# A change to a kernel

A Trainium2 kernel in raw Bass. Each change is traced through the code before it is run; then its result is given, and at the end why.

## The inputs

From the reference program:

~~~python
kernel_name = 'mk_xattn_ffn_d4_seqx_r4_7d67ff'
~~~

The reference program's inputs, by name, type and shape:

~~~text
x: float32 [8, 256, 256]
ctx_1024: float32 [8, 256, 256]
mask_BxS2_bk0: bool [8, 256]
L0_xattn_rms_scale: float32 [256]
L0_xattn_q_w: float32 [4, 256, 64]
L0_xattn_kv_w: float32 [2, 1, 256, 64]
L0_xattn_out_w: float32 [4, 64, 256]
L0_ffn_Wg: float32 [256, 8]
L0_ffn_W1: float32 [8, 256, 512]
L0_ffn_b1: float32 [8, 512]
L0_ffn_W2: float32 [8, 512, 256]
L0_ffn_b2: float32 [8, 256]
L1_xattn_Wq: float32 [256, 256]
L1_xattn_bq: float32 [256]
L1_xattn_Wk: float32 [256, 256]
L1_xattn_bk: float32 [256]
L1_xattn_Wv: float32 [256, 256]
L1_xattn_bv: float32 [256]
L1_xattn_Wo: float32 [256, 256]
L1_xattn_bo: float32 [256]
L1_ffn_gate_W: float32 [256, 8]
L1_ffn_gate_b: float32 [8]
L1_ffn_W1: float32 [8, 256, 512]
L1_ffn_b1: float32 [8, 512]
L1_ffn_W2: float32 [8, 512, 256]
L1_ffn_b2: float32 [8, 256]
L1_ffn_ln_gamma: float32 [256]
L1_ffn_ln_beta: float32 [256]
L2_xattn_ig_kernel: float32 [768, 4]
L2_xattn_ig_bias: float32 [4]
L2_xattn_fg_kernel: float32 [768, 4]
L2_xattn_fg_bias: float32 [4]
L2_xattn_outnorm_weight: float32 [4, 64]
L2_ffn_W_r: float32 [256, 256]
L2_ffn_W_k: float32 [256, 256]
L2_ffn_W_v: float32 [256, 256]
L2_ffn_mu_r: float32 [256]
L2_ffn_mu_k: float32 [256]
L3_xattn_Wq: float32 [256, 256]
L3_xattn_bq: float32 [256]
L3_xattn_Wk: float32 [256, 256]
L3_xattn_bk: float32 [256]
L3_xattn_Wv: float32 [256, 256]
L3_xattn_bv: float32 [256]
L3_xattn_Wo: float32 [256, 256]
L3_xattn_bo: float32 [256]
L3_ffn_router_w: float32 [8, 256]
L3_ffn_router_b: float32 [8]
L3_ffn_W: float32 [8, 256, 512]
L3_ffn_V: float32 [8, 256, 512]
L3_ffn_W_out: float32 [8, 512, 256]
~~~

## The kernel

This version passes the check below. Parts that the changes do not touch are left out, as marked.

~~~python
from contextlib import ExitStack
import numpy as np
import concourse.bass as bass
from concourse import mybir
F32 = mybir.dt.float32
BF16 = mybir.dt.bfloat16
I32 = mybir.dt.int32
U32 = mybir.dt.uint32
U8 = mybir.dt.uint8
ALU = mybir.AluOpType
ACT = mybir.ActivationFunctionType
AX = mybir.AxisListType
P = 128
B, S, D = 8, 256, 256
TPB = S // P
NT = B * TPB
DC = D // P
LN_EPS = 1e-5
E, H = 8, 512
HC = H // P
R = 128
# ... lines 22 to 37 left out
    for sem in sems:
# ... lines 39 to 45 left out
    def sem(n):
        made.append(nc.alloc_semaphore(name + n))
        return made[-1]
# ... lines 49 to 85 left out
    def __init__(self, eng, sem, base=0):
        self.eng, self.sem, self.base, self.n = eng, sem, base, 0
# ... lines 88 to 96 left out
def after(eng, sem, count):
    if count > 0:
        eng.wait_ge(sem, count)
def mha_block(nc, G, ctx, sems, took, layer, ctx_t, rt, incoming=None):
# ... lines 101 to 105 left out
    X, PS, name = G.X, G.PS, layer + "_"
    w, vec, w_landed = G.weights["w_" + layer], G.weights["v_" + layer], G.landed[layer]
    sb = lambda n, shape, dt=F32: ctx.enter_context(nc.sbuf_tensor(name + n, shape, dt))
    sem = lambda n: sems(name + n)
# ... lines 110 to 136 left out
    bo_added, added = sem("bo_added"), sem("added")
# ... lines 138 to 150 left out
    def gpsimd_program(pool):
        pool.wait_ge(w_landed, 16 * 2)
        for b in range(B + 3):
# ... lines 154 to 156 left out
            if b < B:
                pair = slice(TPB * b, TPB * (b + 1))
                pool.wait_ge(var_ready, b + 1)
                pool.tensor_tensor(rstd[:, pair], var_eps[:, pair], G.mhalf(TPB), ALU.pow).then_inc(rstd_ready, 1)
                pool.wait_ge(rstd_ready, b + 1)
                after(pool, xT_done, b)
                for i in range(TPB):
                    t = TPB * b + i
                    ins = pool.tensor_scalar(xn[:, i, :], X[:, t, :], moments[:, t, 0:1], rstd[:, t:t + 1],
                                             ALU.subtract, ALU.mult)
                ins.then_inc(xn_ready, 1)
                pool.wait_ge(xn_ready, b + 1)
                x = X[:, TPB * b:TPB * (b + 1), :]
                pool.tensor_tensor(x, x, bo.unsqueeze(1).to_broadcast([P, TPB, D]), ALU.add).then_inc(bo_added, 1)
# ... lines 171 to 234 left out
    def vector_program(vector):
        arrived = [0]
        def arrive(b, part):
            tiles, pair = (TPB * b, TPB * b + 1), slice(TPB * b, TPB * (b + 1))
            after(vector, arrived_s, arrived[0])
            if part < 2:
                if not incoming:
                    return
                if part == 0:
                    vector.wait_ge(incoming.landed[b % 2], 16 * (b // 2 + 1))
                for i, t in enumerate(tiles):
                    ins = vector.scalar_tensor_tensor(out=X[:, t, :], in0=incoming.ring[:, b % 2, i, part, :],
                                                      scalar=incoming.share[:, part, t:t + 1], in1=X[:, t, :],
                                                      op0=ALU.mult, op1=ALU.add)
                if part:
                    ins.then_inc(summed, 1)
                    vector.wait_ge(summed, b + 1)
                    return
            elif part == 2:
                for t in tiles:
                    ins = vector.bn_stats(stats[:, t, :], X[:, t, :])
            elif part == 3:
                for t in tiles:
                    ins = vector.bn_aggr(moments[:, t, :], stats[:, t, :])
            else:
                vector.tensor_scalar(var_eps[:, pair], moments[:, pair, 1], LN_EPS, None, ALU.add).then_inc(var_ready, 1)
                return
            ins.then_inc(arrived_s, 1)
            arrived[0] += 1
        for part in range(5):
            arrive(0, part)
        vector.memset(nmax[:, :, :, :], 0.0).then_inc(zeros_ready, 1)
        vector.memset(vaug[:, :, :, :, :], 1.0).then_inc(ones_ready, 1)
        for part in range(5):
            arrive(1, part)
# ... lines 270 to 280 left out
        def maximum(n):
# ... lines 282 to 286 left out
            vector.tensor_reduce(nmax[:, p, :, at], ps_s[n % 2][:, :].rearrange("p (k s) -> p k s", s=S),
                                 AX.X, ALU.min).then_inc(max_ready, 1)
# ... lines 289 to 303 left out
        def add(b):
            vector.wait_ge(out_done, b + 1)
            vector.wait_ge(bo_added, b + 1)
            x = X[:, TPB * b:TPB * (b + 1), :]
            vector.tensor_tensor(x, ps_q[:, :].rearrange("p (k d) -> p k d", d=D), x, ALU.add).then_inc(added, 1)
        rt.begin(vector)
        values(0)
        for u in range(LAST + PAIRS):
            b, s = divmod(u, PAIRS)
            if s == 0 and b >= 2:
                vector.wait_ge(added, b - 1)
                rt.moments_of(vector, b - 2)
# ... lines 316 to 321 left out
            if b + 2 < B and 1 <= s <= 5:
                arrive(b + 2, s - 1)
# ... lines 324 to 335 left out
        vector.wait_ge(added, B)
    def tensor_program(pe):
# ... lines 338 to 359 left out
        def project_q(b):
            pe.wait_ge(xnT_ready, b + 1)
            if b:
                after(pe, added, b - 2)
# ... lines 364 to 377 left out
        def scores(u):
# ... lines 379 to 388 left out
            for part in range(TPB):
                at = slice(part * P, (part + 1) * P)
# ... lines 391 to 448 left out
        def count_chosen(b):
            pe.wait_ge(k_ready, min(b + 5, B))
            after(pe, added, b + 2)
# ... lines 452 to 456 left out
        def route(b):
            pe.wait_ge(v_ready, min(b + 4, B))
            after(pe, added, b + 1)
# ... lines 460 to 500 left out
TOKENS = B * S
# ... lines 502 to 504 left out
class Dispatch:
    def __init__(self, nc, G, ctx, sems, name, layer, joint, capacity=None):
        sb = lambda n, shape, dt=F32: ctx.enter_context(nc.sbuf_tensor(name + n, shape, dt))
        sem = lambda n: sems(name + n)
        self.G, self.joint, self.capacity = G, joint, capacity
# ... lines 510 to 512 left out
        self.stats, self.moments = sb("stats", [P, NT, 6]), sb("moments", [P, NT, 2])
        self.var_eps, self.rstd = sb("var_eps", [P, NT]), sb("rstd", [P, NT])
        self.xT = sb("xT", [P, 2, DC, S])
        self.logits, self.best = sb("logits", [P, 2, TPB, E]), sb("best", [P, NT, 8])
        self.best_at = sb("best_at", [P, NT, 8], U32)
        self.expert = sb("expert", [P, NT, 2])
        self.chosen = sb("chosen", [P, 2, TPB, 3, E], BF16)
        self.before, self.ones = sb("before", [P, P], BF16), sb("ones", [P, P], BF16)
        self.rank = sb("rank", [P, TPB, self.W, E])
        self.picked = sb("picked", [P, TPB, 2, E])
        self.src = sb("src", [P, NT, ROW])
        self.running = sb("running", [P, self.W, E])
        self.slot = sb("slot", [P, NT, 2])
        self.slots = sb("slots", [P, NT, 2], U32)
# ... lines 527 to 547 left out
        vector.tensor_copy(self.before[:, :], self.G.const("before"))
# ... lines 549 to 552 left out
    def moments_of(self, vector, b):
        for t in (TPB * b, TPB * b + 1):
            ins = vector.bn_stats(self.stats[:, t, :], self.G.X[:, t, :])
        self.chain(vector, ins)
        for t in (TPB * b, TPB * b + 1):
            ins = vector.bn_aggr(self.moments[:, t, :], self.stats[:, t, :])
        self.chain(vector, ins)
        pair = slice(TPB * b, TPB * (b + 1))
        vector.tensor_scalar(self.var_eps[:, pair], self.moments[:, pair, 1], LN_EPS, None,
                             ALU.add).then_inc(self.moments_ready, 1)
    def root(self, pool, b):
        pair = slice(TPB * b, TPB * (b + 1))
        pool.wait_ge(self.moments_ready, b + 1)
        pool.tensor_tensor(self.rstd[:, pair], self.var_eps[:, pair], self.G.mhalf(TPB), ALU.pow).then_inc(self.rstd_ready, 1)
    def normalize(self, eng, b):
        eng.wait_ge(self.rstd_ready, b + 1)
        for t in (TPB * b, TPB * b + 1):
            ins = eng.tensor_scalar(self.src[:, t, 0:D], self.G.X[:, t, :], self.moments[:, t, 0:1],
                                       self.rstd[:, t:t + 1], ALU.subtract, ALU.mult)
        ins.then_inc(self.xn_ready, 1)
# ... lines 573 to 600 left out
    def choose(self, vector, b):
        pair, q = slice(TPB * b, TPB * (b + 1)), b % 2
        vector.wait_ge(self.logits_done, b + 1)
        after(vector, self.counted, b - 1)
        vector.tensor_tensor(self.logits[:, q, :, :], self.small(b, "logits").rearrange("p (t e) -> p t e", e=E),
                             self.bias[:, :].unsqueeze(1).to_broadcast([P, TPB, E]), ALU.add).then_inc(self.logits_read, 1)
# ... lines 607 to 610 left out
        if not self.joint:
            best = self.best[:, pair, :]
            vector.tensor_tensor(self.weight[:, q, :, :], best, best[:, :, 0:1].to_broadcast([P, TPB, E]),
                                 ALU.subtract).then_inc(self.shifted, 1)
# ... lines 615 to 617 left out
        self.chain(vector, vector.tensor_copy(self.expert[:, pair, :], self.best_at[:, pair, 0:2]))
        self.chain(vector, vector.tensor_tensor(self.chosen[:, q, :, 0:2, :],
                                                self.G.const("iota").unsqueeze(1).unsqueeze(1).to_broadcast([P, TPB, 2, E]),
                                                self.expert[:, pair, :].unsqueeze(3).to_broadcast([P, TPB, 2, E]), ALU.is_equal))
# ... lines 622 to 627 left out
    def count(self, pe, b):
        which = slice(2, 3) if self.joint else slice(0, 2)
        of = lambda t: self.chosen[:, b % 2, t, which, :].rearrange("p k e -> p (k e)")
        n = self.W * E
        rank, total = self.small(b, "rank"), self.small(b, "total")
        before, ones = self.before[:, :], self.ones[:, :]
        pe.wait_ge(self.chosen_ready, b + 1)
        after(pe, self.placed, b)
        pe.matmul(rank[:, 0:n], before, of(0), start=True, stop=True)
        pe.matmul(rank[:, n:2 * n], before, of(1), start=True, stop=False)
        pe.matmul(rank[:, n:2 * n], ones, of(0), start=False, stop=True)
        pe.matmul(total, ones, of(0), start=True, stop=False)
        pe.matmul(total, ones, of(1), start=False, stop=True).then_inc(self.counted, 1)
    def place(self, vector, b):
        pair, q = slice(TPB * b, TPB * (b + 1)), b % 2
        flat = lambda t: t.rearrange("p w e -> p (w e)")
        vector.wait_ge(self.counted, b + 1)
        self.chain(vector, vector.tensor_tensor(self.rank[:, :, :, :].rearrange("p t w e -> p t (w e)"),
                                                self.small(b, "rank").rearrange("p (t n) -> p t n", t=TPB),
                                                flat(self.running[:, :, :]).unsqueeze(1).to_broadcast([P, TPB, self.W * E]),
# ... lines 648 to 651 left out
        if self.joint:
            rank = rank.to_broadcast([P, TPB, 2, E])
        self.chain(vector, vector.tensor_tensor(self.picked[:, :, :, :], self.chosen[:, q, :, 0:2, :], rank, ALU.mult))
        self.chain(vector, vector.tensor_reduce(self.slot[:, pair, :], self.picked[:, :, :, :], AX.X, ALU.add))
        if self.joint:
            vector.tensor_copy(self.src[:, pair, TO:TO + 1], self.expert[:, pair, 0:1])
        else:
            second = self.slot[:, pair, 1:2]
            vector.tensor_scalar(self.src[:, pair, TO:TO + 1], second, 2.0, 1.0, ALU.mult, ALU.add)
            self.chain(vector, vector.tensor_scalar(second, second, 2.0, None, ALU.mult))
            vector.wait_ge(self.weighed, b + 1)
            self.chain(vector, vector.tensor_reduce(self.total[:, :], self.weight[:, q, :, :], AX.X, ALU.add))
            self.chain(vector, vector.reciprocal(self.total[:, :], self.total[:, :]))
            vector.tensor_tensor(self.src[:, pair, SHARE:SHARE + 2], self.weight[:, q, :, 0:2], bcast(self.total[:, :], 2), ALU.mult)
        vector.tensor_copy(self.slots[:, pair, :], self.slot[:, pair, :]).then_inc(self.placed, 1)
# ... lines 667 to 674 left out
    def all_scattered(self):
        return 16 * NT * 2
# ... lines 677 to 679 left out
    def bound(self, vector):
        chain = lambda ins: self.chain(vector, ins)
        region = self.G.const("region").unsqueeze(1).to_broadcast([P, self.W, E])
# ... lines 683 to 685 left out
        chain(vector.tensor_tensor(tiles, self.running[:, :, :], region, ALU.subtract))
# ... lines 687 to 696 left out
        chain(vector.tensor_tensor(first, first, tiles, ALU.subtract))
        chain(vector.scalar_tensor_tensor(out=tiles, in0=region, scalar=1.0 / R, in1=first, op0=ALU.mult, op1=ALU.subtract))
# ... lines 699 to 712 left out
def moe_block(nc, G, ctx, sems, took, name, rt, weights, biases, capacity=None, over_all=True, affine=None, out_rows=None, leaving=None):
    GLU, BOOST = biases is None, affine is not None
# ... lines 715 to 717 left out
    X, PS = G.X, G.PS
    sb = lambda m, shape, dt=F32: ctx.enter_context(nc.sbuf_tensor(name + m, shape, dt))
    sem = lambda n: sems(name + n)
# ... lines 721 to 723 left out
    xt, xT = sb("xt", [P, LATER if BOOST else ROW]), sb("xT", [P, DC, R])
    hT, gate = sb("hT", [P, HC, R]), sb("gate", [P, HC, R]) if GLU else None
    y, z, y2 = sb("y", [P, 2, ROW]), sb("z", [P, 2, D]), sb("y2", [P, D])
    half, base = sb("half", [P, P]), sb("base", [P, 2, D])
# ... lines 728 to 743 stand in the diff
    width = [ROW, LATER]
    pads = [[sb(f"pad{p}{k}", [P, width[p]]) for k in range(2)] for p in range(len(passes))]
    zeroed = sem("zeroed")
# ... lines 747 to 754 left out
        return lambda j: rt.rows(p)[bass.ds(((j + start).with_bounds(min_val=0, max_val=E * CAP_TILES - 1)) * R, R), :]
    def all_stored(eng, at, count):
        pairs = (count + 1) >> 1
# ... lines 758 to 768 stand in the diff
                t = step - behind
                if not 0 <= t < NT:
                    continue
                if k == 0:
                    vector.wait_ge(took_landed[t], 16)
                else:
# ... lines 775 to 812 stand in the diff
        if biases is not None:
# ... lines 814 to 820 stand in the diff
        for p, at in enumerate(passes):
            prime(sync, at.x_landed)
            first = rows_of(sync, p, 0)
# ... lines 824 to 835 left out
            sync.wait_ge(at.xT_ready, PRIMED + count)
            sync.dma_start(xt[:, 0:width[p]], rt.rows(p)[0:R, :]).then_inc(at.x_landed, 16)
            all_stored(sync, at, count)
# ... lines 839 to 848 stand in the diff
            for b in range(B):
                pair = slice(TPB * b, TPB * (b + 1))
                sync.wait_ge(added[1], TPB * (b + 1))
                sync.dma_start(out_rows[:, pair, :], X[:, pair, :]).then_inc(out_stored, 16)
            sync.wait_ge(out_stored, 16 * B)
        sync.wait_ge(passes[-1].x_landed, PRIMED + 16 * count + 16)
        sync.sem_inc(went_on, 1)
    def gpsimd_program(pool):
        for p, at in enumerate(passes):
            for i, k in enumerate((0, 1, 1)):
                at_row = 2 * TOKENS + (3 + 3 * p + i) * R
                pool.dma_start(G.yout[at_row:at_row + R, :], X[:, 0, :]).then_inc(at.stored[k], 16)
# ... lines 861 to 866 left out
        if BOOST:
            rt.pad(pool, 1, pads[1], range(E))
        for p, at in enumerate(passes):
            away, width = (G.rows[1], ROW) if BOOST and p == 0 else (G.yout, D)
            count = pool.value_load(rt.bounds[0:1, p, 0, E - 1:E], min_val=1, max_val=TILES)
            if p:
# ... lines 873 to 880 stand in the diff
                    pool.sem_inc(went_on, 1)
                    if k:
                        pool.wait_ge(at.stored[1], 32 + 16 * j)
# ... lines 884 to 897 stand in the diff
            eng.dma_start(up[q][i][:, :, :], weights[i][e].rearrange("(c p) n -> p c n", p=P)).then_inc(weights_landed[q], 16)
        eng.dma_start(down[q][:, :, :], weights[UP][e].rearrange("(c p) n -> p c n", p=P)).then_inc(weights_landed[q], 16)
    def scalar_program(act):
        rt.turned(act, B - 1)
        if BOOST:
# ... lines 903 to 905 left out
        if not BOOST:
# ... lines 907 to 911 left out
        for p, at in enumerate(passes):
# ... lines 913 to 916 left out
            def expert(e, lo, hi):
                n = E * p + e
                if n + WB - 1 < E * len(passes):
                    if e:
                        act.wait_ge(at.y_done, PRIMED + lo)
                    elif p:
# ... lines 923 to 936 left out
    def vector_program(vector):
        def lay_pads():
            lo, _ = CONST["pads"]
            trash, none, beside = (G.consts[:, lo + k:lo + k + 1] for k in range(3))
            tiles = [pad for of in pads for pad in of]
# ... lines 942 to 945 left out
            for p in range(len(passes)):
                for k in range(2):
                    vector.tensor_scalar(pads[p][k][:, TOK:TOK + 1], trash, float(R * k), None, ALU.add)
                    if BOOST and p == 0:
# ... lines 950 to 952 left out
        rt.moments_of(vector, B - 1)
        rt.place(vector, B - 2)
        rt.normalize(vector, B - 1)
# ... lines 956 to 960 left out
        if BOOST:
            shares(vector.memset(y[:, :, D:ROW], 0.0))
            shares(vector.tensor_scalar(half[:, :], G.const("ident"), 0.5, None, ALU.mult))
        if not BOOST:
            vector.tensor_tensor(weight[:, :, :], rt.best[:, :, :], rt.best[:, :, 0:1].to_broadcast([P, NT, 8]),
                                 ALU.subtract).then_inc(shifted, 1)
# ... lines 967 to 970 left out
        def share_out():
            vector.wait_ge(weight_ready, 1)
            shares(vector.tensor_reduce(total[:, :], weight[:, :, :] if over_all else weight[:, :, 0:2], AX.X, ALU.add))
# ... lines 974 to 983 left out
        for p, at in enumerate(passes):
# ... lines 985 to 1005 left out
            if not BOOST:
                share_out()
            def expert(e, lo, hi):
                with vector.Fori(lo, hi) as j:
# ... lines 1010 to 1035 left out
                    if not BOOST:
# ... lines 1037 to 1043 left out
                    elif p:
# ... lines 1045 to 1048 left out
                                                    in1=base[:, bass.ds(j % 2, 1), :].rearrange("p o d -> p (o d)"),
                                                    op0=ALU.mult, op1=ALU.add).then_inc(at.y_ready, 1)
                    else:
                        vector.tensor_tensor(out_to(y), ps_y[:, 0:D], b2[:, e, :], ALU.add).then_inc(at.y_ready, 1)
# ... lines 1053 to 1061 stand in the diff
        rt.count(pe, B - 2)
        keep_busy(pe, G, PS[7], 6)
        rt.turn(pe, B - 1)
# ... lines 1065 to 1109 left out
def shared(nc, ctx, name):
    sems = semaphores(nc, ctx, name)
    return sems, ctx.enter_context(nc.sbuf_tensor(name + "took", [P, NT, 2, D], F32))
class Handed:
    def __init__(self, nc, G, ctx, sems):
        self.yout = G.yout
        self.ring = ctx.enter_context(nc.sbuf_tensor("ring", [P, 2, TPB, 2, D], F32))
        self.share = ctx.enter_context(nc.sbuf_tensor("ring_share", [P, 2, NT], F32))
        self.landed = [sems(f"ring{r}_landed") for r in range(2)]
    def load(self, eng, b):
        rows = self.yout[2 * S * b:2 * S * (b + 1), :].rearrange("(i p k) d -> p i (k d)", i=TPB, k=2)
# ... lines 1121 to 1126 left out
def l0(nc, G, a, handed):
    with ExitStack() as ctx:
        sems, took = shared(nc, ctx, "l0_")
        rt = Dispatch(nc, G, ctx, sems, "r0_", "route0", True)
        attend = l0_attention(nc, G, ctx, sems, took, a, rt)
        experts = moe_block(nc, G, ctx, sems, took, "f0_", rt, (a["W1_0"], a["W2_0"]), (a["b1_0"], a["b2_0"]), leaving=handed)
        in_one_block(nc, G.PS, rt, attend, experts)
def l1(nc, G, a, handed):
    with ExitStack() as ctx:
        sems, took = shared(nc, ctx, "l1_")
        rt = Dispatch(nc, G, ctx, sems, "r1_", "route1", False)
        attend = mha_block(nc, G, ctx, sems, took, "mha1", a["ctxT"], rt, handed)
        experts = moe_block(nc, G, ctx, sems, took, "f1_", rt, (a["W1_1"], a["W2_1"]), (a["b1_1"], a["b2_1"]), affine=a["affine1"])
        in_one_block(nc, G.PS, rt, attend, experts)
def l3(nc, G, a):
    with ExitStack() as ctx:
        sems, took = shared(nc, ctx, "l3_")
        rt = Dispatch(nc, G, ctx, sems, "r3_", "route3", True, CAPACITY)
        attend = mha_block(nc, G, ctx, sems, took, "mha3", a["ctxT"], rt)
        experts = moe_block(nc, G, ctx, sems, took, "f3_", rt, (a["W_3"], a["V_3"], a["Wout_3"]), None, capacity=CAPACITY,
# ... lines 1147 to 1149 left out
def l0_attention(nc, G, ctx, sems, took, a, rt):
    HEADS, DH, HALF = 4, 64, 32
    RMS_EPS = 1e-6
    X, PS, name = G.X, G.PS, "a0_"
    sb = lambda n, shape, dt=F32: ctx.enter_context(nc.sbuf_tensor(name + n, shape, dt))
    sem = lambda n: sems(name + n)
    w, wk, wv, gain = (G.weights[n] for n in ("w_att0", "wk_att0", "wv_att0", "gain_att0"))
    context = sb("context", [P, NT, D])
    mask, fill = sb("mask", [P, B, S], U8), sb("fill", [P, B, S], BF16)
    kept = took[:, 8:12, :, :].rearrange("p a i s -> p (a i) s")
    share = sb("share", [P, P], BF16)
    stats, moments = sb("stats", [P, NT, 6]), sb("moments", [P, NT, 2])
    c_stats, c_moments = sb("c_stats", [P, NT, 6]), sb("c_moments", [P, NT, 2])
    square = sb("square", [P, TPB])
    squares, factors = sb("squares", [P, B, 2 * TPB]), sb("factors", [P, B, 2 * TPB])
    xn, cn, xnT, cnT = (took[:, at, :, :] for at in range(12, 16))
# ... lines 1166 to 1169 left out
    prob, probT = took[:, 0:HEADS, :, :], took[:, HEADS:2 * HEADS, :, :]
    encT = sb("encT", [P, DC, S])
    x_in, c_in = [sem(f"x{b}_in") for b in range(B)], [sem(f"c{b}_in") for b in range(B)]
# ... lines 1173 to 1180 left out
    scaled, p_done, copied, pv_done = sem("scaled"), sem("p_done"), sem("copied"), sem("pv_done")
    encT_ready, out_done, added = sem("encT_ready"), sem("out_done"), sem("added")
    ps_x, ps_k, ps_o, ps_p, ps_s = PS[0], PS[1], PS[2], PS[3], PS[4:8]
    def sync_program(sync):
        def load(b, c):
            pair = slice(TPB * b, TPB * (b + 1))
            sync.dma_start(X[:, pair, :], G.x_rows[:, pair, :]).then_inc(x_in[b], 16)
            if c:
                sync.dma_start(context[:, pair, :], G.ctx_rows[:, pair, :]).then_inc(c_in[b], 16)
# ... lines 1190 to 1200 left out
    def gpsimd_program(pool):
        def roots(b):
            pool.wait_ge(squares_ready, b + 1)
            pool.tensor_tensor(factors[:, b, :], squares[:, b, :], G.mhalf(2 * TPB), ALU.pow).then_inc(factors_ready, 1)
# ... lines 1205 to 1207 left out
        for w_ in range(B + 1):
            if w_ + 2 < B:
                roots(w_ + 2)
            if 0 < w_ < B:
                rt.root(pool, w_ - 1)
                rt.normalize(pool, w_ - 1)
            if w_ >= 3:
                rt.scatter(pool, w_ - 3)
    def scalar_program(act):
# ... lines 1217 to 1219 left out
        act.dma_start(mask[:, :, :].rearrange("p b s -> p (b s)"), a["kept"].to_broadcast([P, B * S])).then_inc(mask_in, 16)
        def normalize(b):
            act.wait_ge(c_in[b], 16)
            act.wait_ge(factors_ready, b + 1)
            after(act, xT_done, b)
            for i in range(TPB):
                ins = act.activation(cn[:, i, :], context[:, TPB * b + i, :], ACT.Copy,
                                     scale=factors[:, b, TPB + i:TPB + i + 1])
            ins.then_inc(cn_ready, 1)
# ... lines 1229 to 1259 left out
        normalize(0)
# ... lines 1261 to 1263 left out
        normalize(1)
        keys(0)
        values(0)
        for w_ in range(B + 1):
# ... lines 1268 to 1284 left out
            if w_ + 2 < B:
                normalize(w_ + 2)
# ... lines 1287 to 1293 left out
    def vector_program(vector):
        step = Chain(vector, chain_s)
        vector.memset(share[:, :], 1.0 / HALF).then_inc(share_ready, 1)
        def moments_in(b):
            pair = slice(TPB * b, TPB * (b + 1))
            vector.wait_ge(x_in[b], 16)
            for t in (TPB * b, TPB * b + 1):
                vector.bn_stats(stats[:, t, :], X[:, t, :])
            vector.wait_ge(c_in[b], 16)
            for t in (TPB * b, TPB * b + 1):
                ins = vector.bn_stats(c_stats[:, t, :], context[:, t, :])
            step(ins)
            for t in (TPB * b, TPB * b + 1):
                vector.bn_aggr(moments[:, t, :], stats[:, t, :])
                ins = vector.bn_aggr(c_moments[:, t, :], c_stats[:, t, :])
            step(ins)
            vector.tensor_scalar(squares[:, b, 0:TPB], moments[:, pair, 1], 1.0 + RMS_EPS, RMS_EPS * LN_EPS,
                                 ALU.mult, ALU.add)
            step(vector.tensor_tensor(square[:, :], c_moments[:, pair, 0], c_moments[:, pair, 0], ALU.mult))
            vector.scalar_tensor_tensor(out=squares[:, b, TPB:2 * TPB], in0=square[:, :], scalar=RMS_EPS,
                                        in1=c_moments[:, pair, 1], op0=ALU.add, op1=ALU.add).then_inc(squares_ready, 1)
        def normalize(b):
            vector.wait_ge(factors_ready, b + 1)
            after(vector, xT_done, b)
            for i in range(TPB):
                t = TPB * b + i
                ins = vector.tensor_scalar(xn[:, i, :], X[:, t, :], moments[:, t, 0:1], factors[:, b, i:i + 1],
                                           ALU.subtract, ALU.mult)
            ins.then_inc(xn_ready, 1)
# ... lines 1323 to 1326 left out
        def turn_q(b):
# ... lines 1328 to 1330 left out
            for to, factor in ((by_cos, "cosq"), (by_sin, "sinq")):
                ins = vector.tensor_tensor(to[:, :, :], halves, G.const(factor).unsqueeze(1).to_broadcast([P, 2, S]), ALU.mult)
# ... lines 1333 to 1335 left out
            vector.tensor_tensor(q[:, 0, :], by_cos[:, 0, :], by_sin[:, 1, :], ALU.subtract)
            vector.tensor_tensor(q[:, 1, :], by_cos[:, 1, :], by_sin[:, 0, :], ALU.add).then_inc(q_ready, 1)
        def maximum(b, h):
            vector.wait_ge(s_done, HEADS * b + h + 1)
            vector.tensor_reduce(nmax[:, b % 2, h, :], ps_s[h][:, :].rearrange("p (i s) -> p i s", s=S),
                                 AX.X, ALU.min).then_inc(max_ready, 1)
        def reciprocal(b, h):
# ... lines 1343 to 1345 left out
            vector.tensor_tensor(prob[:, h, :, :], prob[:, h, :, :], bcast(recip[:, b % 2, h, :], S), ALU.mult).then_inc(scaled, 1)
        def add(b):
            vector.wait_ge(out_done, b + 1)
            x = X[:, TPB * b:TPB * (b + 1), :]
            vector.tensor_tensor(x, ps_o[:, :].rearrange("p (i d) -> p i d", d=D), x, ALU.add).then_inc(added, 1)
        moments_in(0)
        vector.wait_ge(G.landed["att0"], 16 * 4)
        step(vector.tensor_scalar(gain[:, :], gain[:, :], 1.0, None, ALU.add))
        for c in range(DC):
            for part in (w[:, 0, c, :], wk[:, c, :], wv[:, c, :]):
                ins = vector.tensor_scalar(part, part, gain[:, c:c + 1], None, ALU.mult)
        ins.then_inc(scaled_w, 1)
        normalize(0)
# ... lines 1359 to 1364 left out
        normalize(1)
        rt.begin(vector)
        for w_ in range(B + 1):
# ... lines 1368 to 1387 left out
            if 0 < w_ < B:
                vector.wait_ge(added, w_)
                rt.moments_of(vector, w_ - 1)
            if w_ + 2 < B:
                normalize(w_ + 2)
# ... lines 1393 to 1396 left out
        vector.wait_ge(added, B)
    def tensor_program(pe):
# ... lines 1399 to 1436 left out
        def scores(b):
# ... lines 1438 to 1440 left out
            for i in range(TPB):
                for part in (None, 0, 1):
                    for h in range(HEADS):
                        rows, to = slice(HALF * h, HALF * (h + 1)), ps_s[h][:, i * S:(i + 1) * S]
                        if part is None:
                            pe.matmul(to, share[rows, :], fill[rows, b, :], start=True, stop=False)
                            continue
# ... lines 1448 to 1450 left out
        def turn_probabilities(b, h):
            n = HEADS * b + h
            pe.wait_ge(scaled, n + 1)
# ... lines 1454 to 1458 left out
        def values(b, j):
            pe.wait_ge(copied, HEADS * b + 2 * (j + 1))
            pe.wait_ge(v_ready, b + 1)
            after(pe, added, b)
# ... lines 1463 to 1494 left out
        for w_ in range(B + 1):
# ... lines 1496 to 1524 left out
                route(w_ - 2, w_)
    return Programs(sync_program, gpsimd_program, scalar_program, vector_program, tensor_program)
def l2(nc, G, a):
# ... lines 1528 to 1539 stand in the diff
        numT, sumT = sb("numT", [P, DC, S]), sb("sumT", [P, S])
        stats, moments = sb("stats", [P, 2, TPB, 6]), sb("moments", [P, B, TPB, 2])
        var_eps, rstd = sb("var_eps", [P, B, TPB]), sb("rstd", [P, B, TPB])
        f_stats, f_moments = sb("f_stats", [P, 2, TPB, 6]), sb("f_moments", [P, B, TPB, 2])
# ... lines 1544 to 1556 left out
        ctx_in, w_in = [sem(f"ctx{b}_in") for b in range(B)], sem("w_in")
# ... lines 1558 to 1569 left out
        h_ready, gained, added = sem("h_ready"), sem("gained"), sem("added")
# ... lines 1571 to 1576 left out
        z_at, f_at, m_at, gT_at = (slice(0, 16), slice(16, 24), slice(24, 32), slice(128, 128 + S))
        by_tile = lambda ap: ap.rearrange("p (k n) -> p k n", k=TPB)
        lines = slice(0, P, LINE)
        pair = lambda b: slice(TPB * b, TPB * (b + 1))
        BLOCKS = ((0, 0, 0), (1, S, P))
# ... lines 1582 to 1591 stand in the diff
            def normalize(b):
                root_of(b)
                pool.wait_ge(rstd_ready, b + 1)
                after(pool, xT_done, b - 1)
                for i in range(TPB):
                    ins = pool.tensor_scalar(xn[:, b % 2, i, :], X[:, TPB * b + i, :], moments[:, b, i, 0:1],
                                             rstd[:, b, i:i + 1], ALU.subtract, ALU.mult)
                ins.then_inc(xn_ready, 1)
            def f_normalize(b):
                pool.wait_ge(f_var_ready, b + 1)
                pool.tensor_tensor(f_rstd[:, b, :], f_var_eps[:, b, :], G.mhalf(TPB), ALU.pow).then_inc(f_rstd_ready, 1)
                pool.wait_ge(f_rstd_ready, b + 1)
                after(pool, fT_done, b)
                for i in range(TPB):
                    ins = pool.tensor_scalar(fxn[:, i, :], X[:, TPB * b + i, :], f_moments[:, b, i, 0:1],
                                             f_rstd[:, b, i:i + 1], ALU.subtract, ALU.mult)
                ins.then_inc(fxn_ready, 1)
            def finish(b):
                pool.wait_ge(total_ready, b + 1)
                pool.tensor_tensor(root[:, :, :].rearrange("p k n -> p (k n)"), total[:, :, :].rearrange("p k n -> p (k n)"),
                                   G.mhalf(TPB * HEADS), ALU.pow).then_inc(root_ready, 1)
                pool.wait_ge(h_ready, b + 1)
                pool.tensor_tensor(h[:, :, :], h[:, :, :], out_gain[:, :].unsqueeze(1).to_broadcast([P, TPB, D]),
                                   ALU.mult).then_inc(gained, 1)
                pool.wait_ge(gained, b + 1)
                x = X[:, pair(b), :]
                pool.tensor_tensor(x, x, h[:, :, :], ALU.add).then_inc(added, 1)
            def f_add(b):
# ... lines 1620 to 1632 stand in the diff
                    f_add(w_ - 2)
            pool.wait_ge(f_added, B)
        @block.scalar
        def _(act):
# ... lines 1637 to 1639 left out
            def values_in(b):
                act.wait_ge(centred, b + 1)
                act.copy(v[:, pair(b), :].rearrange("p k d -> p (k d)"), ps_o[b % 2][:, :]).then_inc(v_ready, 1)
# ... lines 1643 to 1717 left out
                    f_turned(w_ - 1)
                if w_ + 2 < B:
                    x_turned(w_ + 2)
# ... lines 1721 to 1735 stand in the diff
                for i in range(TPB):
                    ins = vector.tensor_scalar(xn[:, b % 2, i, :], X[:, TPB * b + i, :], moments[:, b, i, 0:1],
                                               rstd[:, b, i:i + 1], ALU.subtract, ALU.mult)
                ins.then_inc(first_ready, 1)
            def f_mean_and_var(b):
                vector.wait_ge(added, b + 1)
                moments_of(f_moments, f_stats, f_var_eps, f_var_ready, b)
            def gates_in(b):
                vector.wait_ge(gates_done, b + 1)
                after(vector, g_ready, b)
                after(vector, lf_ready, b)
                step(vector.tensor_tensor(z[:, :, :], by_tile(ps_g[:, z_at]),
                                          gate_bias[:, :].unsqueeze(1).to_broadcast([P, TPB, 2 * HEADS]), ALU.add))
                vector.scalar_tensor_tensor(out=soft[:, :, :], in0=z[:, :, HEADS:], scalar=-1.0, in1=z[:, :, HEADS:],
                                            op0=ALU.mult, op1=ALU.max).then_inc(abs_ready, 1)
            def log_forget(b):
                vector.wait_ge(soft_ready, b + 1)
                after(vector, summed, b)
                vector.scalar_tensor_tensor(out=lf[:, :, :], in0=z[:, :, HEADS:], scalar=0.0, in1=soft[:, :, :],
                                            op0=ALU.min, op1=ALU.subtract).then_inc(lf_ready, 1)
            def gains(b):
# ... lines 1757 to 1762 left out
                vector.tensor_tensor(g[:, b % 2, :, lines], z[:, :, 0:HEADS], top[:, :, :], ALU.subtract).then_inc(g_ready, 1)
# ... lines 1764 to 1784 left out
            def norms(b):
# ... lines 1786 to 1799 left out
                step(vector.tensor_reduce(total[:, :, :].rearrange("p k n -> p (k n)"),
                                          square[:, :, :].rearrange("p k (h v) -> p (k h) v", v=DH), AX.X, ALU.add))
                vector.scalar_tensor_tensor(out=total[:, :, :], in0=total[:, :, :], scalar=1.0 / DH, in1=small[:, :, :],
                                            op0=ALU.mult, op1=ALU.add).then_inc(total_ready, 1)
            def scale(b):
                vector.wait_ge(root_ready, b + 1)
                after(vector, added, b)
# ... lines 1807 to 1809 left out
            def mix(b, i, done):
                if i:
                    vector.wait_ge(fT_ready, b + 1)
                    after(vector, r_mixed, b)
                    step(vector.tensor_tensor(step_x[:, :, :], fT[:, :, 1:S + 1], fT[:, :, 0:S], ALU.subtract))
# ... lines 1815 to 1819 left out
            def outputs(b):
                vector.wait_ge(v_done, b + 1)
                vector.wait_ge(recep_ready, b + 1)
# ... lines 1823 to 1842 stand in the diff
            vector.wait_ge(w_in, 16 * 4)
            for w_ in range(B + 2):
                now, more = w_ < B, w_ + 1 < B
                if now:
                    weigh(w_, 0)
# ... lines 1848 to 1853 stand in the diff
                    mean_and_var(w_ + 2)
# ... lines 1855 to 1860 stand in the diff
                if now:
                    keep_sums(w_)
                if more:
# ... lines 1864 to 1876 left out
        def _(pe):
# ... lines 1878 to 1909 left out
            def sum_up(b):
                pe.wait_ge(lf_ready, b + 1)
                at = lambda k: slice(f_at.start + HEADS * k, f_at.start + HEADS * (k + 1))
# ... lines 1913 to 1926 left out
            def spread(b, c):
# ... lines 1928 to 1932 left out
                for to, lo, masked in ((0, 0, True), (P, P, False), (S, P, True)):
# ... lines 1934 to 1936 left out
                    for j in range(2):
                        line = slice(LINE * (2 * c + j), LINE * (2 * c + j + 1))
# ... lines 1939 to 1941 left out
            def qk(b, c):
# ... lines 1943 to 1946 left out
                for k, to, lo in BLOCKS:
                    for j in range(2):
                        half = slice(DH * j, DH * (j + 1))
# ... lines 1950 to 2060 left out
class Shared:
    def __init__(self, X, consts, PS):
        self.X, self.consts, self.PS = X, consts, PS
# ... lines 2064 to 2066 left out
    def mhalf(self, n):
        return self.const("half")[:, 0:n]
# ... lines 2069 to 2075 left out
def build(nc, a, out):
    x_rows = a["x"].rearrange("b (k p) d -> p (b k) d", p=P)
    out_rows = out.rearrange("b (k p) d -> p (b k) d", p=P)
    with ExitStack() as ctx:
        X = ctx.enter_context(nc.sbuf_tensor("X", [P, NT, D], F32))
        consts = ctx.enter_context(nc.sbuf_tensor("consts", [P, CONSTS], F32))
        PS = [ctx.enter_context(nc.psum_tensor(f"bank{i}", [P, 512], F32)) for i in range(8)]
        stored = ctx.enter_context(nc.semaphore("stored"))
        G = Shared(X, consts, PS)
        G.weights, G.landed = {}, {}
        for layer, parts in KEPT.items():
            G.landed[layer] = ctx.enter_context(nc.semaphore(f"weights_{layer}_landed"))
            for n, shape in parts:
                G.weights[n] = ctx.enter_context(nc.sbuf_tensor("kept_" + n, [P] + shape, F32))
        G.out_rows, G.out_written = out_rows, False
        G.rows = [nc.dram_tensor(f"rows{i}", ((i + 1) * (SPARE + 2 * R), ROW), F32, kind="Internal").ap() for i in range(2)]
        G.yout = nc.dram_tensor("yout", (2 * TOKENS + 9 * R, D), F32, kind="Internal").ap()
        G.x_rows, G.ctx_rows = x_rows, a["ctx"].rearrange("b (k p) d -> p (b k) d", p=P)
        def keep(eng, layer):
            for n, shape in KEPT[layer]:
# ... lines 2096 to 2098 left out
                elif len(shape) == 2:
# ... lines 2100 to 2103 left out
        G.keep = keep
        for layer in LAYERS:
            layer(nc, G, a)
        with nc.Block() as block:
            @block.sync
            def _(sync):
                if not G.out_written:
                    sync.dma_start(out_rows, X[:, :, :]).then_inc(stored, 16)
# ... lines 2112 to 2119 left out
def constants():
# ... lines 2121 to 2130 left out
    put("token", 2 * (P * np.arange(NT)[None, :] + p))
# ... lines 2132 to 2153 left out
def kernel(**inputs):
# ... lines 2155 to 2181 left out
    laid["affine1"] = cat(rows(i["L1_ffn_ln_gamma"]), rows(i["L1_ffn_ln_beta"]))
# ... lines 2183 to 2203 left out
~~~

## The check

Each version is built for the chip and then run in the instruction-level simulator with its race detector on. The run must end, and the outputs must be finite and agree with the reference within bounds. A version can fail by a data race, a semaphore race, a deadlock, NaN or inf, wrong values, a read of memory that it has not written, or a refusal by the build. The simulator fills memory that was never written with NaN and refuses most reads of bytes that still belong to an earlier tile. The race detector takes semaphore waits and drains, with what follows from them, as order. Queue order serves between TensorE's matmuls and transposes, except in the row-tile case below; on another engine it does not order a compute instruction's write after an earlier compute instruction's read, whatever the distance. It also counts as data races, when nothing orders them, two engines on one PSUM bank and 32-partition quadrant, reads included; two matmuls from different row tiles of one tiling mode into one bank and quadrant; and two Pool instructions in which different Q7 cores both read or both write the same 16 partitions, the cores being counted from each operand's start partition. A wait on an engine's compute instruction covers its earlier compute instructions. Most reads of SBUF or PSUM bytes last written under another tensor's name are refused, padding included.

## Change 1, to the kernel above

~~~diff
--- before.py
+++ after.py
@@ -728,16 +728,12 @@
     marks, to = sb("marks", [P, TILES + 1, 4]), sb("to", [P, 2], U32)
     weight, total = sb("weight", [P, NT, 8]), sb("total", [P, NT])
     share, kept = leaving.share if leaving else sb("share", [P, 2, NT]), sb("kept", [P, NT, 2])
-    gamma_beta = sb("gamma_beta", [P, 2, D])
-    z_stats, z_moments = sb("z_stats", [P, NT, 6]), sb("z_moments", [P, NT, 2])
-    z_var, z_rstd = sb("z_var", [P, NT]), sb("z_rstd", [P, NT])
+    beta = sb("beta", [P, D])
     biases_landed, affine_landed = sem("biases_landed"), sem("affine_landed")
     weights_landed = [sem(f"weights{q}_landed") for q in range(WB)]
     shifted, weight_ready, share_s = sem("shifted"), sem("weight_ready"), sem("shares")
     took_landed = [sem(f"took{t}_landed") for t in range(NT)]
-    added, stats_done = [sem("first_added"), sem("both_added")], sem("stats_done")
-    z_ready, z_root, scaled, gained, out_stored = sem("z_ready"), sem("z_root"), sem("scaled"), sem("gained"), sem("out_stored")
-    shifted_x = sem("shifted_x")
+    added, out_stored = [sem("first_added"), sem("both_added")], sem("out_stored")
     went_on = sem("went_on")
     ps_t, ps_y, ps_h = PS[4], PS[5], [PS[6], PS[7]]
     passes = [Pass(sem, p) for p in range(2 if BOOST else 1)]
@@ -758,11 +754,6 @@
         for k in range(2):
             eng.wait_ge(at.stored[k], 16 * (k + 1) + 16 * pairs)
             eng.sem_inc(went_on, 1)
-    def gain(pool, b):
-        pair = slice(TPB * b, TPB * (b + 1))
-        pool.wait_ge(scaled, b + 1)
-        pool.tensor_tensor(took[:, pair, 1, :], took[:, pair, 1, :],
-                           gamma_beta[:, 0, :].unsqueeze(1).to_broadcast([P, TPB, D]), ALU.mult).then_inc(gained, 1)
     def combine(vector):
         for step in range(NT + 1):
             for behind, k in ((0, 0), (1, 1)):
@@ -775,38 +766,6 @@
                     vector.wait_ge(added[0], t + 1)
                 vector.scalar_tensor_tensor(out=X[:, t, :], in0=took[:, t, k, :], scalar=share[:, k, t:t + 1],
                                             in1=X[:, t, :], op0=ALU.mult, op1=ALU.add).then_inc(added[k], 1)
-    def fuse(vector):
-        def finish(b):
-            pair = slice(TPB * b, TPB * (b + 1))
-            vector.wait_ge(z_root, b + 1)
-            for t in (TPB * b, TPB * b + 1):
-                ins = vector.tensor_scalar(took[:, t, 1, :], took[:, t, 0, :], z_moments[:, t, 0:1], z_rstd[:, t:t + 1],
-                                           ALU.subtract, ALU.mult)
-            ins.then_inc(scaled, 1)
-        def add(b):
-            x = X[:, TPB * b:TPB * (b + 1), :]
-            vector.wait_ge(shifted_x, b + 1)
-            vector.wait_ge(gained, b + 1)
-            vector.tensor_tensor(x, x, took[:, TPB * b:TPB * (b + 1), 1, :], ALU.add)
-        for b in range(B):
-            pair = slice(TPB * b, TPB * (b + 1))
-            for t in (TPB * b, TPB * b + 1):
-                vector.wait_ge(took_landed[t], 16)
-                ins = vector.bn_stats(z_stats[:, t, :], took[:, t, 0, :])
-            ins.then_inc(stats_done, 1)
-            if b >= 2:
-                add(b - 2)
-            vector.wait_ge(stats_done, 2 * b + 1)
-            for t in (TPB * b, TPB * b + 1):
-                ins = vector.bn_aggr(z_moments[:, t, :], z_stats[:, t, :])
-            ins.then_inc(stats_done, 1)
-            vector.wait_ge(stats_done, 2 * b + 2)
-            vector.tensor_scalar(z_var[:, pair], z_moments[:, pair, 1], LN_EPS, None, ALU.add).then_inc(z_ready, 1)
-            if b:
-                finish(b - 1)
-        add(B - 2)
-        finish(B - 1)
-        add(B - 1)
     def sync_program(sync):
         for n in range(WB - 1):
             load(sync, n)
@@ -814,7 +773,7 @@
             sync.dma_start(b1[:, :, :].rearrange("p e c -> p (e c)"), biases[0]).then_inc(biases_landed, 16)
             sync.dma_start(b2[:, :, :].rearrange("p e d -> p (e d)"), biases[1]).then_inc(biases_landed, 16)
         if BOOST:
-            sync.dma_start(gamma_beta[:, :, :].rearrange("p i d -> p (i d)"), affine).then_inc(affine_landed, 16)
+            sync.dma_start(beta[:, :], affine[:, D:2 * D]).then_inc(affine_landed, 16)
         sync.wait_ge(rt.ends_ready, 1)
         rt.pad(sync, 0, pads[0], (0,))
         sync.wait_ge(rt.bounds_ready, 1)
@@ -839,10 +798,7 @@
         if leaving:
             for b in range(2):
                 leaving.load(sync, b)
-        for t in () if leaving else range(NT):
-            if BOOST:
-                sync.dma_start(took[:, t, 0, :], G.yout[P * t:P * (t + 1), :]).then_inc(took_landed[t], 16)
-                continue
+        for t in () if leaving or BOOST else range(NT):
             sync.dma_start(took[:, t, :, :].rearrange("p k d -> p (k d)"),
                            G.yout[2 * P * t:2 * P * (t + 1), :].rearrange("(p k) d -> p (k d)", k=2)).then_inc(took_landed[t], 16)
         if out_rows is not None:
@@ -873,8 +829,7 @@
                 pool.wait_ge(affine_landed, 16)
                 for b in range(B):
                     x = X[:, TPB * b:TPB * (b + 1), :]
-                    pool.tensor_tensor(x, x, gamma_beta[:, 1, :].unsqueeze(1).to_broadcast([P, TPB, D]),
-                                       ALU.add).then_inc(shifted_x, 1)
+                    pool.tensor_tensor(x, x, beta[:, :].unsqueeze(1).to_broadcast([P, TPB, D]), ALU.add)
             with pool.Fori(0, (count + 1) >> 1) as j:
                 for k in range(2):
                     pool.wait_ge(at.y_ready, PRIMED + 2 * j + k + 1)
@@ -884,14 +839,6 @@
                         pool.sem_inc(went_on, 1)
                     pool.indirect_dma_start(away[:, :], bass.IndirectOffsetOnAxis(to[:, k:k + 1], 0),
                                             (z if p else y)[:, k, 0:width], None).then_inc(at.stored[k], 16)
-        if BOOST:
-            for b in range(B):
-                pair = slice(TPB * b, TPB * (b + 1))
-                pool.wait_ge(z_ready, b + 1)
-                pool.tensor_tensor(z_rstd[:, pair], z_var[:, pair], G.mhalf(TPB), ALU.pow).then_inc(z_root, 1)
-                if b:
-                    gain(pool, b - 1)
-            gain(pool, B - 1)
     def load(eng, n):
         q, e = n % WB, n % E
         for i in reversed(range(UP)):
@@ -1053,9 +1000,7 @@
             count = each_expert(ends, expert)
             vector.wait_ge(at.y_ready, PRIMED + count)
             vector.sem_inc(at.y_ready, 1)
-        if BOOST:
-            fuse(vector)
-        elif not leaving:
+        if not leaving and not BOOST:
             combine(vector)
     def tensor_program(pe):
         pe.wait_ge(rt.w_landed, 32)
@@ -1528,12 +1473,18 @@
     HEADS, DH = 4, 64
     LINE = 32
     BEYOND = 2.0e38
+    RING = 3
     X, PS, name = G.X, G.PS, "l2_"
     with ExitStack() as ctx:
         sb = lambda n, shape, dt=F32: ctx.enter_context(nc.sbuf_tensor(name + n, shape, dt))
         sem = semaphores(nc, ctx, name)
         gates_w, gate_bias, out_gain = (G.weights[n] for n in ("gates_2", "gate_bias_2", "out_gain_2"))
         ctxT = sb("ctxT", [P, B, DC, S])
+        fused, gamma = sb("fused", [P, RING, TPB, D]), sb("gamma", [P, D])
+        z_stats, z_moments = sb("z_stats", [P, 2, TPB, 6]), sb("z_moments", [P, B, TPB, 2])
+        z_var, z_rstd = sb("z_var", [P, B, TPB]), sb("z_rstd", [P, B, TPB])
+        fused_in, gamma_in = [sem(f"fused{r}_in") for r in range(RING)], sem("gamma_in")
+        z_ready, z_root, z_scaled, z_gained, z_added = sem("z_ready"), sem("z_root"), sem("z_scaled"), sem("z_gained"), sem("z_added")
         w, mu = sb("w", [P, 3, DC, D]), sb("mu", [P, 2, DC])
         ident_b, beyond = sb("ident_b", [P, P], BF16), sb("beyond", [P, P], BF16)
         v = sb("v", [P, NT, D])
@@ -1582,10 +1533,29 @@
         block = ctx.enter_context(nc.Block())
         @block.sync
         def _(sync):
+            def arrive(b):
+                after(sync, z_added, b - RING + 1)
+                sync.dma_start(fused[:, b % RING, :, :], G.yout[S * b:S * (b + 1), :].rearrange("(i p) d -> p i d", p=P)).then_inc(fused_in[b % RING], 16)
+            arrive(0)
+            sync.dma_start(gamma[:, :], a["affine1"][:, 0:D]).then_inc(gamma_in, 16)
             for b in range(B):
                 sync.dma_start(ctxT[:, b, :, :], a["ctxT"][b].rearrange("(c p) s -> p c s", p=P)).then_inc(ctx_in[b], 16)
+                if 0 < b < RING:
+                    arrive(b)
+            for b in range(RING, B):
+                arrive(b)
         @block.gpsimd
         def _(pool):
+            def z_root_of(b):
+                pool.wait_ge(z_ready, b + 1)
+                pool.tensor_tensor(z_rstd[:, b, :], z_var[:, b, :], G.mhalf(TPB), ALU.pow).then_inc(z_root, 1)
+            def z_add(b):
+                pool.wait_ge(z_scaled, b + 1)
+                z_ = fused[:, b % RING, :, :]
+                pool.tensor_tensor(z_, z_, gamma[:, :].unsqueeze(1).to_broadcast([P, TPB, D]), ALU.mult).then_inc(z_gained, 1)
+                pool.wait_ge(z_gained, b + 1)
+                x = X[:, pair(b), :]
+                pool.tensor_tensor(x, x, z_, ALU.add).then_inc(z_added, 1)
             def root_of(b):
                 pool.wait_ge(var_ready, b + 1)
                 pool.tensor_tensor(rstd[:, b, :], var_eps[:, b, :], G.mhalf(TPB), ALU.pow).then_inc(rstd_ready, 1)
@@ -1620,13 +1590,24 @@
                 pool.wait_ge(out_ready, b + 1)
                 x = X[:, pair(b), :]
                 pool.tensor_tensor(x, x, out[:, :, :], ALU.add).then_inc(f_added, 1)
-            for b in range(2):
-                root_of(b)
+            z_root_of(0)
+            pool.wait_ge(gamma_in, 16)
+            z_add(0)
+            root_of(0)
+            z_root_of(1)
+            z_add(1)
+            z_root_of(2)
+            root_of(1)
+            z_add(2)
             for w_ in range(B + 2):
                 if 0 < w_ <= B:
                     f_normalize(w_ - 1)
+                if w_ + 3 < B:
+                    z_root_of(w_ + 3)
                 if w_ + 2 < B:
                     normalize(w_ + 2)
+                if w_ + 3 < B:
+                    z_add(w_ + 3)
                 if w_ < B:
                     finish(w_)
                 if w_ >= 2:
@@ -1721,15 +1702,25 @@
         @block.vector
         def _(vector):
             step = Chain(vector, chain_s)
-            def moments_of(of, stats_of, eps_of, ready, b):
+            def moments_of(of, stats_of, eps_of, ready, b, x=None):
                 for i in range(TPB):
-                    ins = vector.bn_stats(stats_of[:, b % 2, i, :], X[:, TPB * b + i, :])
+                    ins = vector.bn_stats(stats_of[:, b % 2, i, :], X[:, TPB * b + i, :] if x is None else x[:, i, :])
                 step(ins)
                 for i in range(TPB):
                     ins = vector.bn_aggr(of[:, b, i, :], stats_of[:, b % 2, i, :])
                 step(ins)
                 vector.tensor_scalar(eps_of[:, b, :], of[:, b, :, 1], LN_EPS, None, ALU.add).then_inc(ready, 1)
+            def z_mean_and_var(b):
+                vector.wait_ge(fused_in[b % RING], 16 * (b // RING + 1))
+                moments_of(z_moments, z_stats, z_var, z_ready, b, fused[:, b % RING, :, :])
+            def z_normalize(b):
+                vector.wait_ge(z_root, b + 1)
+                for i in range(TPB):
+                    z_ = fused[:, b % RING, i, :]
+                    ins = vector.tensor_scalar(z_, z_, z_moments[:, b, i, 0:1], z_rstd[:, b, i:i + 1], ALU.subtract, ALU.mult)
+                ins.then_inc(z_scaled, 1)
             def mean_and_var(b):
+                vector.wait_ge(z_added, b + 1)
                 moments_of(moments, stats, var_eps, var_ready, b)
             def normalize(b):
                 vector.wait_ge(rstd_ready, b + 1)
@@ -1823,20 +1814,26 @@
                 after(vector, f_added, b)
                 vector.tensor_tensor(out[:, :, :].rearrange("p k d -> p (k d)"), ps_s[1][:, :],
                                      recep[:, :, :].rearrange("p k d -> p (k d)"), ALU.mult).then_inc(out_ready, 1)
-            mean_and_var(0)
+            z_mean_and_var(0)
             vector.wait_ge(G.landed["mlstm"], 16 * 3)
             vector.tensor_tensor(gates_w[:, 1, :, :], gates_w[:, 1, :, :], gates_w[:, 2, :, :], ALU.add).then_inc(gates_summed, 1)
+            z_normalize(0)
             vector.memset(fT[:, :, 0:1], 0.0)
             vector.memset(zeros[:, :], 0.0)
-            normalize(0)
             vector.memset(g[:, :, :, :], 0.0).then_inc(laid, 1)
-            mean_and_var(1)
+            z_mean_and_var(1)
+            mean_and_var(0)
             vector.tensor_copy(ident_b[:, :], G.const("ident"))
             vector.tensor_scalar(beyond[:, :], G.const("upto"), -BEYOND, BEYOND, ALU.mult, ALU.add).then_inc(laid, 1)
+            normalize(0)
+            z_normalize(1)
+            z_mean_and_var(2)
             vector.wait_ge(laid, 2)
+            gates_in(0)
+            z_normalize(2)
+            mean_and_var(1)
+            log_forget(0)
             normalize(1)
-            gates_in(0)
-            log_forget(0)
             gains(0)
             maxima(0)
             tops(0)
@@ -1848,6 +1845,8 @@
                     weigh(w_, 1)
                 if 0 < w_ <= B:
                     f_mean_and_var(w_ - 1)
+                if w_ + 3 < B:
+                    z_mean_and_var(w_ + 3)
                 if more:
                     gates_in(w_ + 1)
                 if w_ + 2 < B:
@@ -1855,6 +1854,8 @@
                 if now:
                     weigh(w_, 2)
                     weigh(w_, 3)
+                if w_ + 3 < B:
+                    z_normalize(w_ + 3)
                 if more:
                     log_forget(w_ + 1)
                     gains(w_ + 1)
~~~

### Trace

1. Hunks in order.
- 728: `gamma_beta`, z statistics and their semaphores leave `moe_block`; `beta` [P, D] arrives.
- 758, 775: `gain` and `fuse` go.
- 814: the affine DMA fills `beta` from `affine[:, D:2 * D]`.
- 839: no `took` load under BOOST.
- 873: the X shift uses `beta` and loses `shifted_x`.
- 884, 1053: the Pool and Vector tails of BOOST go.
- 1528: l2 gains `fused` (3 slots), `gamma`, z statistics and nine semaphores.
- 1582: sync gets `arrive`; Pool gets `z_root_of` and `z_add`.
- 1620: Pool prologue and loop reordered.
- 1721: `moments_of` takes `x`; `z_mean_and_var` and `z_normalize` are new; `mean_and_var` waits `z_added`.
- 1823, 1848, 1855: Vector order.

2. Removed waits in l1. Incs of `shifted_x`, `scaled`, `gained`, `z_root`, `z_ready` and `stats_done` leave together with their printed waits. `added` and `out_stored` keep their names. `added[1]` is waited only under `out_rows`; l1 passes none. `combine` still runs for l3, the case with neither `leaving` nor BOOST, and its `took` loads remain. No printed line keeps a dropped name.

3. Is the l1 shift of X complete before l2? `pool.tensor_tensor(x, x, beta...)` now has no increment. The next X accesses are in l2's own Block. In the passing code the last X write of l1 was Vector's `add(B - 1)`, also without an increment, and l2's Pool `normalize` read X for other batches. That passing cross-engine access shows the change of block supplying the order; the shift stands before the same boundary. `pool.wait_ge(affine_landed, 16)` still stands before the read of `beta`, whose single DMA gives 16.

4. Is yout final when l2 loads it? Stores of pass 1 go to `G.yout` with `.then_inc(at.stored[k], 16)`. Sync runs `all_stored(sync, at, count)`, waiting `16 * (k + 1) + 16 * pairs` on each: the priming copies and every pair. That is the full count of each DMA, which the Trainium skill (DMA page) requires before landed data may be read. The old load followed the same call; the new one is a block later.

5. Layout and arithmetic. The old load put row P*t+p in `took[p, t, 0]`. The new one takes rows S*b..S*b+255 as `(i p) d -> p i d`, so fused[p, r, i] is row P*(2b+i)+p, matching X[:, 2b+i]. Gamma is columns 0:D and beta D:2D, as in the old [2, D] view. The result is X + beta + gamma*(z-mean)*rstd, with the beta addition first, as before.

6. Ring, by hand. `after(sync, z_added, b - RING + 1)`: b=0,1,2 give -2,-1,0, no wait. b=3 waits 1, so slot 0 was consumed by `z_add(0)`; b=7 waits 5, so batch 4 in slot 1 is finished. Vector waits `16 * (b // RING + 1)`: b=2 gives 16 on slot 2, b=3 gives 32 on slot 0, b=7 gives 48 on slot 1. Only one load per slot semaphore is in flight, since reloading needs `z_added`, which follows Vector's wait. The shared-semaphore hazard of the skill's DMA page does not arise.

7. Is the in-place work on `fused` ordered? `bn_stats` reads it, then `step(ins)` chains before `bn_aggr`, and again before `z_var`. `z_normalize(b)` waits `z_root` b+1, which Pool raises after `z_ready`; its write therefore follows the reads. Pool's multiply waits `z_scaled`; its add waits `z_gained`. Vector's z statistics alternate two slots, and the chained waits cover their reuse. The sync overwrite waits on the final add. Every fused byte is DMA-written before being read; `gamma` is guarded by `gamma_in` 16.

8. X in l2. `mean_and_var(b)` waits `z_added` b+1. Vector's own `normalize` follows it. Pool's `normalize(b)` waits `rstd_ready`, downstream of `var_ready`, hence of that addition's completion. `finish` comes later, through `h_ready`. Pool operands all start at partition 0 and lie in SBUF, so each Q7 core stays on its own 16 partitions.

9. Prologue between Vector and Pool. Vector raises z_ready 1; Pool z_root 1; Vector z_scaled 1; Pool z_added 1. Vector raises z_ready 2 and var_ready 1; Pool `root_of(0)` gives rstd_ready 1, then z_root 2. Vector `normalize(0)` and `z_normalize(1)` give z_scaled 2; Pool z_added 2. Vector z_ready 3; Pool z_root 3, then it waits var_ready 2. Vector passes `gates_in(0)`, then z_scaled 3, `mean_and_var(1)`: z_added 2 holds, var_ready 2. Pool gives rstd_ready 2 and `z_add(2)`. Vector reaches `normalize(1)`. This pair has no cycle.

10. Does `gates_in(0)` or `log_forget(0)` need batch 1? Formerly `normalize(1)` preceded both; now it follows both. If PE or ACT turned batch 1 before producing `gates_done` 1 or `soft_ready` 1, Vector would hang. Their prologues are left out. In the steady loop, printed Vector order is gates_in(w+1), mean_and_var(w+2), log_forget(w+1), and ACT ends with `x_turned(w_ + 2)`; the new prologue is the same shape at w=-1. This does not prove the prologue, and remains the residual risk.

11. Steady loop. At w=0 Vector's `z_mean_and_var(3)` needs slot 0 reloaded, released by z_added 1. Pool `z_root_of(3)` follows. Vector `gates_in(1)` uses batch 1, normalized already; `mean_and_var(2)` needs z_added 3 from the prologue. Pool `normalize(2)` gets var_ready 3. Vector `z_normalize(3)` needs z_root 4, raised before Pool's `normalize(2)`. Pool `z_add(3)` then precedes `finish(0)`, whose inputs come from Vector's later norms and scale.

At w=1 Vector's `f_mean_and_var(0)` waits added 1, from Pool's w=0 `finish(0)`; Pool `f_normalize(0)` then `z_root_of(4)`; `mean_and_var(3)` has z_added 4. At w=4 the last batch, 7, is added; `mean_and_var(7)` at w=5 finds 8. From w=5 both guards are false. The new dependence of `z_normalize` on Pool's `f_normalize(w-1)` waits only `fT_done` w-1, the previous round's turn.

12. Build. New l2 bytes per partition: 6144 + 1024 + 96 + 128 + 64 + 64 = 7520. The l2 total cannot be formed from printed lines, so no overflow is shown. `mhalf(2)` matches z_var [P, 2]; scalars [P, 1] are fp32; no PSUM operand is added.

13. Weighing. No printed line yields a fault. The riskiest new access is the reload of a ring slot, closed by `after(sync, z_added, b - RING + 1)`. What may still fail is the moved `normalize(1)`, a hang if unseen PE or ACT prologues want batch 1 first; less likely, space. The forecast is a pass.

Verdict before the run: it passes the check (chance of passing: 75 in 100).

### Result

The version passed the check.

## Why change 1 passed

A near version deadlocked:

~~~text
DeadlockException: Deadlock detected!
simulate(): machine quiescent with 38 timeline(s) still parked — deadlock:
  core 0 I-11921: parked on SemWait { wait: SyncWait { sync_type: semaphore, id: 116, ant_name: Some("l2_z_added"), wait_mode: sem_ge_imm, wait_value: Some(3), wait_reg: None }, receive_overhead_ns: 0 }
  core 0 I-11944: parked on SemWait { wait: SyncWait { sync_type: semaphore, id: 132, ant_name: Some("l2_var_ready"), wait_mode: sem_ge_imm, wait_value: Some(2), wait_reg: None }, receive_overhead_ns: 35 }
[cut]
~~~

From that version to this one:

~~~diff
--- before.py
+++ after.py
@@ -1597,6 +1597,6 @@
             z_root_of(1)
             z_add(1)
+            z_root_of(2)
             root_of(1)
-            z_root_of(2)
             z_add(2)
             for w_ in range(B + 2):
~~~

The delicate place is Pool's prologue. `z_root_of(2)` stands before `root_of(1)`, and that order keeps it live.

Vector issues `z_normalize(2)` before `mean_and_var(1)`. The first waits for `z_root` 3, raised by `z_root_of(2)`; the second raises `var_ready` to 2, which `root_of(1)` awaits. In this version Pool raises `z_root` to 3 from `z_ready` 3 alone, so Vector goes on, raises `var_ready` to 2 and releases `root_of(1)`.

The near version swaps the two Pool calls. Pool then waits for `var_ready` 2 while Vector waits for `z_root` 3, which Pool has not reached. The message shows a wait on `l2_var_ready` for 2, which fits `root_of(1)`. The other printed wait, `l2_z_added` for 3, is likely sync's `arrive(5)`: 5 - 3 + 1 = 3, while `z_add(0)` and `z_add(1)` have given only 2. Vector's wait is not among the uncut lines; the code gives it. The deciding rule comes from the code: each engine's program passes its waits in order, so a producer placed behind a wait that depends on it is never reached.

On a chip. No chip run of this version is shown, and a pass in the simulator leaves that open.

The trace in hindsight. The forecast was right. Step 9 decided it: "Pool z_root 3, then it waits var_ready 2" is the order that the near version reverses, though the step does not say what the other order would do, and step 13 ranks the ring reload as riskiest instead.

Step 11 is false where it says `f_normalize` "waits only `fT_done` w-1". It also waits for `f_var_ready` w and `f_rstd_ready` w. The conclusion stands: Vector's `f_mean_and_var(w_ - 1)` comes before `z_normalize(w_ + 3)`.

Step 3 is also false where it says that the old access "shows the change of block supplying the order". Pool's `normalize` waited, through `root_of`, for `var_ready`, which Vector raised after its `add(B - 1)`, and a wait on an engine's compute instruction covers its earlier compute instructions. That access therefore shows nothing about the block boundary.

Step 10 rested on left-out PE and ACT prologues, step 3 on the unseen block boundary, and step 12 formed no l2 total. The pass settles these three doubts for the build and simulator only.

To carry over. When a new stage is threaded through two engines' prologues, list each engine's waits and increments in program order and check that no increment stands behind a wait which the other engine can meet only after receiving it.
